# A change to a kernel

A Trainium2 kernel in raw Bass. Each change is traced through the code before it is run; then its result is given, and at the end why.

## The inputs

The reference program's inputs, by name, type and shape:

~~~text
x: float32 [32, 112, 512]
ctx_2048: float32 [32, 375, 512]
mask_BxS2_ik0: int32 [32, 375]
L0_attn_qkv: float32 [512, 1536]
L0_attn_o_proj: float32 [512, 512]
L0_attn_gamma: float32 [512]
L0_attn_beta: float32 [512]
L0_xattn_Wq: float32 [512, 512]
L0_xattn_bq: float32 [512]
L0_xattn_Wk: float32 [512, 512]
L0_xattn_bk: float32 [512]
L0_xattn_Wv: float32 [512, 512]
L0_xattn_bv: float32 [512]
L0_xattn_Wo: float32 [512, 512]
L0_xattn_bo: float32 [512]
L0_xattn_ln_gamma: float32 [512]
L0_xattn_ln_beta: float32 [512]
L0_xattn_residual_scale: float32 []
L0_ffn_w1: float32 [2048, 512]
L0_ffn_b1: float32 [2048]
L0_ffn_w2: float32 [512, 2048]
L0_ffn_b2: float32 [512]
~~~

## The kernel

This version passes the check below. Parts that the changes do not touch are left out, as marked.

~~~python
from contextlib import ExitStack
import concourse.bass as bass
from concourse import mybir
F32 = mybir.dt.float32
F32R = mybir.dt.float32r
BF16 = mybir.dt.bfloat16
I32 = mybir.dt.int32
ALU = mybir.AluOpType
ACT = mybir.ActivationFunctionType
AX_X = mybir.AxisListType.X
AX_XY = mybir.AxisListType.XY
B, S, D = 32, 112, 512
T = 375
TP = 376
P = 128
C = D // P
GB = 4
NG = B // GB
GT = GB * S
# ... lines 20 to 28 left out
ROUND = 12582912.0
# ... lines 30 to 37 left out
def wait(eng, sem, value):
    if isinstance(value, int) and value <= 0:
        return
    eng.wait_ge(sem, value)
def steps(eng, body, n, lead):
    for k in range(lead):
        body(k, k % 2, k // 2)
    with eng.Fori(lead // 2, (n - 2) // 2) as i:
# ... lines 46 to 49 left out
def span(start, n):
    return slice(start, start + n) if isinstance(start, int) else bass.ds(start, n)
class Names:
    def __init__(self, nc, ctx, tag):
        self.nc, self.ctx, self.tag = nc, ctx, tag
    def sb(self, name, shape, dt=F32):
        return self.ctx.enter_context(self.nc.sbuf_tensor(f"{self.tag}_{name}", shape, dt))
    def banks(self, name, n, dt=F32, width=512):
        return [self.ctx.enter_context(self.nc.psum_tensor(f"{self.tag}_{name}{i}", [P, width], dt)) for i in range(n)]
    def sem(self, name):
        if self.tag == "sa":
            LEFT.setdefault("counts", []).append(self.nc.alloc_semaphore(name=f"{self.tag}_{name}"))
            return LEFT["counts"][-1]
        return self.ctx.enter_context(self.nc.semaphore(f"{self.tag}_{name}"))
def row(ap, n=S):
    return ap.rearrange("(a d) -> a d", a=1).broadcast_to([n, ap.shape[0]])
def self_attention(nc, x, wqT, wkT, wvT, wo, gamma, beta, xwq, xbq, w1, w2, xw, ctxT, tokens, wraw, wA, wZ, wQ, w1q, w2q, sw1, sw2, x1_d, q_d):
    stays = ExitStack()
    s = Names(nc, stays, "left")
    xn = [s.sb(f"xn{i}", [P, C, GT], F32R) for i in range(2)]
    qraw, qb = s.sb("qraw", [P, C, D]), s.sb("qb", [P, 5, C, S])
    x1_out, q_out = s.sem("x1_out"), s.sem("q_out")
    LEFT.update(w2q=w2q, stays=stays, cx=[t[:, :, 0:TP] for t in xn], wo=(qraw, xw[2]), x1_out=x1_out, q_out=q_out, qb=qb)
    with ExitStack() as ctx:
        n = Names(nc, ctx, "sa")
        ident = n.sb("ident", [P, P])
        causal = n.sb("causal", [S, GB, S])
        half = n.sb("half", [P, GB])
# ... lines 78 to 87 left out
        xnT = n.sb("xnT", [P, C, GT])
        gT = n.sb("gT", [P, C, GT])
        qa = n.sb("qa", [P, 3, C, S])
        sc = n.sb("sc", [S, GB, S])
        pr = n.sb("pr", [S, GB, S])
        pT = n.sb("pT", [S, GB, S])
        nmax, rsum, rinv = n.sb("nmax", [S, GB]), n.sb("rsum", [S, GB]), n.sb("rinv", [S, GB])
        nbias = n.sb("nbias", [S, GB])
        st, mv, ve, rstd = (n.sb("st", [S, GB, 6]), n.sb("mv", [S, GB, 2]), n.sb("ve", [S, GB]), n.sb("rstd", [S, GB]))
        st1, mv1, ve1, rstd1 = (n.sb("st1", [P, GB, 6]), n.sb("mv1", [P, GB, 2]), n.sb("ve1", [P, GB]), n.sb("rstd1", [P, GB]))
# ... lines 98 to 121 left out
        x_v = x.rearrange("(g b) s d -> g s b d", b=GB)
# ... lines 123 to 125 left out
        LAST = NG - 1
# ... lines 127 to 132 left out
        def pieces(g):
            lo = g * GT % D
            n0 = min(GT, D - lo)
            return [(0, n0, lo)] + ([(n0, GT - n0, 0)] if n0 < GT else [])
        def batches(g):
            return slice(g // 2 * 8, g // 2 * 8 + 3) if g % 2 == 0 else slice(g // 2 * 8 + 3, g // 2 * 8 + 8)
        @block.sync
        def _(sp):
            for c in range(C):
                for k, w in enumerate((wqT, wkT)):
                    sp.dma_start(raw[k][:, c, :], w[:, c, :]).then_inc(w_in[c], 16)
            sp.dma_start(xh[0], x_v[0]).then_inc(x0_in, 16)
            for k, w in enumerate((wvT, wo)):
# ... lines 146 to 161 left out
            for g in range(NG):
                if g + 2 < NG:
                    sp.wait_ge(u_int, g + 2)
                    unit(g + 2)
                elif g + 2 == NG:
                    sp.wait_ge(u_int, NG)
# ... lines 168 to 185 left out
                if g + 2 < NG:
# ... lines 187 to 191 left out
            sp.wait_ge(x1_ok, tile0(NG))
            sp.dma_start(x1_t[:, tile0(LAST):tile0(NG), :], own[1][:, 0:tiles(LAST), :]).then_inc(x1_out, 16)
            for h in range(2):
                sp.wait_ge(q_ok, 4 * LAST + 2 * h + 2)
                half_q = slice(h * 2 * S, (h + 1) * 2 * S)
                sp.dma_start(q_v[:, batches(LAST), half_q], q_s[1][:, :, half_q]).then_inc(q_out, 16)
        @block.gpsimd
        def _(pool):
# ... lines 200 to 205 left out
            nc.gpsimd.affine_select(out=causal[:], in_=causal[:], compare_op=ALU.is_ge, fill=-3.0e38, base=0,
                                    pattern=[[0, GB], [-1, S]], channel_multiplier=1).then_inc(const_ok, 1)
            def norm(g):
                pool.wait_ge(ve_ok, g + 1)
                nc.gpsimd.tensor_tensor(rstd[:], ve[:], half[0:S, 0:GB], ALU.pow).then_inc(rstd_ok, 1)
# ... lines 211 to 214 left out
            for g in range(NG):
# ... lines 216 to 223 left out
        def _(act):
            def product_high(k):
                act.wait_ge(prod_done, k + 1)
                w = wA if k < 4 else wZ
                nc.scalar.copy(w[0][:, k % 4, :], bG[k][:, 0:D]).then_inc(prod_hi, 1)
            def queries(g, chunks=range(C)):
                for c in chunks:
# ... lines 231 to 234 left out
                    if g % 2 == 0:
                        nc.scalar.activation(qa[:, :, c, :], by_batch(bank[:, 0:3 * S]), ACT.Identity, bias=bq[:, c:c + 1])
                        end = nc.scalar.activation(qb[:, 0, c, 0:columns(g) - 3 * S], bank[:, 3 * S:columns(g)], ACT.Identity, bias=bq[:, c:c + 1])
                    else:
                        nc.scalar.activation(qb[:, 0, c, S - columns(g) + GT:S], bank[:, 0:columns(g) - GT], ACT.Identity, bias=bq[:, c:c + 1])
                        end = nc.scalar.activation(qb[:, 1:5, c, :], by_batch(bank[:, columns(g) - GT:columns(g)]), ACT.Identity, bias=bq[:, c:c + 1])
                    end.then_inc(q_ok, 1)
            def x1_high(g):
                for c in range(C):
# ... lines 244 to 246 left out
                    nc.scalar.copy(x1T[0][:, c, 0:columns(g)], bX[c][:, 0:columns(g)]).then_inc(x1hi_ok, 1)
            def unit(g, f):
                if g % 2 == 0:
                    act.wait_ge(u_turn, 2 * g + f + 1)
                    nc.scalar.copy(w1q[:, f, g // 2 * D:(g // 2 + 1) * D], bW[:, 0:D]).then_inc(u_ok, 1)
            def turned(g):
                for c in range(C):
# ... lines 254 to 257 left out
                    nc.scalar.activation(xnT[:, c, :], bX[c][:, 0:GT], ACT.Identity,
                                         bias=bet[:, c:c + 1], scale=gam[:, c:c + 1]).then_inc(xnT_ok, 1)
            def mixed(g):
                for c in range(C):
                    act.wait_ge(ut_done, 4 * g + c + 1)
                    nc.scalar.activation(gT[:, c, :], bX[c][:, 0:GT], ACT.Identity,
                                         bias=bet[:, c:c + 1], scale=gam[:, c:c + 1]).then_inc(u32_ok, 1)
                    for at, size, to in pieces(g):
                        high = nc.scalar.activation(u[0][:, c, to:to + size], bX[c][:, at:at + size], ACT.Identity,
                                                    bias=bet[:, c:c + 1], scale=gam[:, c:c + 1])
                    high.then_inc(uhi_ok, 1)
            def body(g):
                for c in range(C):
                    act.wait_ge(g_done, 4 * g + c + 1)
                    wait(act, ulo_ok, 4 * (g - 1) + c + 1)
                    nc.scalar.copy(gT[:, c, :], bM[c % 2][:, 0:GT]).then_inc(g_ok, 1)
# ... lines 274 to 281 left out
                for j in range(GB):
                    nc.scalar.activation(pr[:, j, :], sc[:, j, :], ACT.Exp, bias=nbias[:, j:j + 1], scale=ASCALE,
# ... lines 284 to 290 left out
                nc.scalar.copy(pT[:, :, :].rearrange("p b s -> p (b s)"), bP[0:S, 0:GT]).then_inc(pt_ok, 1)
# ... lines 292 to 304 left out
            for g in range(NG):
# ... lines 306 to 309 left out
            act.wait_ge(g_done, 4 * NG)
            nc.scalar.copy(xn[0][:, :, 0:TP], wraw[:, :, 0:TP]).then_inc(chi_ok, 1)
# ... lines 312 to 315 left out
        def _(dve):
# ... lines 317 to 321 left out
            def statistics(g):
# ... lines 323 to 326 left out
                for j in range(GB):
# ... lines 328 to 330 left out
                for j in range(GB):
                    nc.vector.bn_aggr(mv[:, j, :], st[:, j, :]).then_inc(stat, 1)
                dve.wait_ge(stat, 8 * g + 8)
                nc.vector.tensor_scalar(ve[:], mv[:, :, 1], EPS, None, ALU.add).then_inc(ve_ok, 1)
            def normalise(g):
                dve.wait_ge(rstd_ok, g + 1)
                for j in range(GB):
                    nc.vector.tensor_scalar(xh[g % 2][:, j, :], xh[g % 2][:, j, :], mv[:, j, 0:1], rstd[:, j:j + 1],
                                            ALU.subtract, ALU.mult).then_inc(xhat_ok, 1)
            def results(g):
                dve.wait_ge(r_in[g % 2], 16 * (g // 2 + 1))
                for k in range(tiles(g)):
# ... lines 343 to 345 left out
                    nc.vector.scalar_tensor_tensor(out=tile, in0=bM[k % 2][:, 0:D], scalar=0.5, in1=tile,
                                                   op0=ALU.mult, op1=ALU.add).then_inc(res_ok, 1)
                    dve.wait_ge(res_ok, i + 1)
                    nc.vector.bn_stats(st1[:, k, :], tile).then_inc(stat1, 1)
            def x1_moments(g):
# ... lines 351 to 355 left out
                nc.vector.tensor_scalar(ve1[:, 0:tiles(g)], mv1[:, 0:tiles(g), 1], EPS / 4, None, ALU.add).then_inc(ve1_ok, 1)
            def x1_norm(g):
                dve.wait_ge(rstd1_ok, g + 1)
                for k in range(tiles(g)):
                    tile = own[g % 2][:, k, :]
                    nc.vector.tensor_scalar(tile, tile, mv1[:, k, 0:1], rstd1[:, k:k + 1], ALU.subtract, ALU.mult).then_inc(x1_ok, 1)
# ... lines 362 to 374 left out
            def unit(g):
                par, pair = g % 2, g // 2
                nch = C if par == 0 else 1
                scale = sw1[:, pair * C:pair * C + C] if par == 0 else sw2[:, pair:pair + 1]
# ... lines 379 to 382 left out
                nc.vector.tensor_scalar(wstep[:, 0:nch], wmax[:, 0:nch], 1.0 / QMAX, QEPS, ALU.mult, ALU.max).then_inc(u_step, 1)
                dve.wait_ge(u_step, 3 * g + 2)
                nc.vector.tensor_copy(scale, wstep[:, 0:nch])
                nc.vector.reciprocal(winv[:, 0:nch], wstep[:, 0:nch]).then_inc(u_step, 1)
                dve.wait_ge(u_step, 3 * g + 3)
                for c in range(C):
                    k = c if par == 0 else 0
                    nc.vector.tensor_scalar(wraw[:, c, :], wraw[:, c, :], winv[:, k:k + 1], ROUND, ALU.mult,
                                            ALU.add).then_inc(u_round, 1)
                dve.wait_ge(u_round, 4 * g + 4)
                if par == 0:
                    wait(dve, u_turn, 4 * pair)
                    nc.vector.tensor_scalar(wint[:], flat, -ROUND, None, ALU.add).then_inc(u_int, 1)
                else:
                    nc.vector.tensor_scalar(w2q[:, :, pair * P:(pair + 1) * P], flat.rearrange("p (m i) -> p m i", m=M), -ROUND, None,
                                            ALU.add).then_inc(u_int, 1)
# ... lines 399 to 411 left out
            def body(g):
# ... lines 413 to 418 left out
                else:
                    dve.wait_ge(g_done, 4 * NG)
# ... lines 421 to 425 left out
                nc.vector.tensor_tensor(sc[:].rearrange("p b s -> p (b s)"), bS[0:S, 0:GT],
                                        causal[:].rearrange("p b s -> p (b s)"), ALU.add).then_inc(sc_ok, 1)
# ... lines 428 to 430 left out
                nc.vector.tensor_scalar(nbias[:], nmax[:], -ASCALE, None, ALU.mult).then_inc(nb_ok, 1)
# ... lines 432 to 436 left out
                for j in range(GB):
                    nc.vector.tensor_scalar(pr[:, j, :], pr[:, j, :], rinv[:, j:j + 1], None, ALU.mult).then_inc(pn_ok, 1)
# ... lines 439 to 460 left out
            for g in range(NG):
# ... lines 462 to 472 left out
        def _(pe):
            def product(out, lhs, rhs, done, late=None):
                order = [(c, k) for c in range(C) for k in range(3)] if late is None else [(c, k) for k in range(3) for c in range(C)]
                for i, (c, k) in enumerate(order):
# ... lines 477 to 479 left out
                    mm = nc.tensor.matmul(out, lhs(l, c), rhs(r, c), start=i == 0, stop=i == len(order) - 1)
# ... lines 481 to 535 left out
            def turned(g):
                pe.wait_ge(xhat_ok, 4 * g + 4)
                for c in range(C):
# ... lines 539 to 544 left out
                    for j in range(GB):
                        mm = nc.tensor.transpose(bX[c][:, j * S:(j + 1) * S], xh[g % 2][:, j, c * P:(c + 1) * P], ident[0:S, 0:S])
                    mm.then_inc(tx_done, 1)
            def mixed(g):
                pe.wait_ge(pt_ok, g + 1)
                for c in range(C):
# ... lines 551 to 554 left out
                    for j in range(GB):
                        mm = nc.tensor.matmul(bX[c][:, j * S:(j + 1) * S], xh[g % 2][:, j, c * P:(c + 1) * P], pT[:, j, :], start=True, stop=True)
                    mm.then_inc(ut_done, 1)
            def body(g):
                pe.wait_ge(xlo_ok, 4 * g + 4)
                for c in range(C):
# ... lines 561 to 570 left out
                    product(bM[c % 2][:, 0:GT], lambda l, k: wA[l][:, k, c * P:(c + 1) * P],
# ... lines 572 to 578 left out
                for j in range(GB):
# ... lines 580 to 597 left out
                for j in range(GB):
# ... lines 599 to 621 left out
            for g in range(NG):
# ... lines 623 to 629 left out
def cross_attention(nc, ctxT, maskT, craw, w, bk, bv, bo, ln_gamma, ln_beta, rscale, x1_d, q_d, x2_d, x2_first, amax):
    later = ExitStack()
    x2_out = [later.enter_context(nc.semaphore(f"left_x2_out{p}")) for p in range(2)]
    LEFT.update(later=later, x2_out=x2_out)
    with ExitStack() as ctx:
# ... lines 635 to 696 left out
        def _(sp):
# ... lines 698 to 710 left out
            sp.wait_ge(x1_out, 16 * NG)
            sp.dma_start(wraw_o[:], xwo).then_inc(wo_in, 16)
            sp.wait_ge(q_out, 16 * (NG + 1))
            def body(b, par, pair):
# ... lines 715 to 724 left out
                if isinstance(b, int) and b == B - 2:
                    sp.dma_start(x2_first[:], x2_d[0:GB].rearrange("b s d -> s b d")).then_inc(first_in, 16)
# ... lines 727 to 731 left out
        def _(pool):
# ... lines 733 to 739 left out
            def x1_beta(t):
# ... lines 741 to 743 left out
                nc.gpsimd.tensor_tensor(x1[t % 2][:], x1[t % 2][:], bet[:], ALU.add).then_inc(x1b_ok, 1)
# ... lines 745 to 750 left out
            def body(b, par, pair):
                tail = tile_of(b - 1)
                for h in range(C):
                    if h == 3 and tail is not None and not last(b):
                        norm2(tail)
                    if not (last(b) and h >= 2):
                        pool.wait_ge(pr_ok, 12 * b + 3 * h + 3)
                        wait(pool, ps_ok, 4 * b + h)
                        nc.gpsimd.tensor_tensor(psum01[:], third(h, 0), third(h, 1), ALU.add).then_inc(p01_ok, 1)
                        pool.wait_ge(p01_ok, 4 * b + h + 1)
                        wait(pool, sum_done, 4 * b + h - 1)
                        nc.gpsimd.tensor_tensor(psum[h % 2][:], psum01[:], third(h, 2), ALU.add).then_inc(ps_ok, 1)
# ... lines 763 to 772 left out
        def _(act):
            def split_high(b, par):
# ... lines 775 to 777 left out
                nc.scalar.copy(cx[par][0], craw).then_inc(chi_ok, 1)
            act.wait_ge(bk_in, 16 * NFIRST)
            def keys(b, m):
                act.wait_ge(k_done, 4 * b + m + 1)
                nc.scalar.activation(kf[:, m, :], bKV[0][:, 0:TP], ACT.Identity, bias=bkt[:, m:m + 1]).then_inc(k_ok, 1)
            def values(b, par, t):
# ... lines 784 to 786 left out
                nc.scalar.copy(v[par][:, t, :], bKV[1][0:TW, 0:D]).then_inc(v_ok, 1)
# ... lines 788 to 791 left out
            def body(b, par, pair):
                for h in range(C):
# ... lines 794 to 797 left out
                    nc.scalar.activation(pr[h][:], bSC[0:TW, :, 0:TC * S], ACT.Exp, scale=XSCALE).then_inc(exp_ok, 1)
# ... lines 799 to 809 left out
            for i, ints, bank in w2_blocks:
                act.wait_ge(w2_turn, i + 1)
                nc.scalar.copy(ints, bank.rearrange("p (m o) -> p m o", m=M2)).then_inc(w2_ok, 1)
        @block.vector
        def _(dve):
# ... lines 815 to 820 left out
            nc.vector.tensor_scalar(keep[:], keep[:], 0.5, E50, ALU.is_gt, ALU.mult).then_inc(top_ok, 1)
# ... lines 822 to 825 left out
            nc.vector.tensor_tensor(rs2[:], rs[:], rs[:], ALU.mult).then_inc(top_ok, 1)
# ... lines 827 to 832 left out
            def attended(b, h):
# ... lines 834 to 838 left out
                nc.vector.tensor_tensor(at[:], bank[:, 0:S], rinv[:], ALU.mult).then_inc(at_ok, 1)
# ... lines 840 to 842 left out
                for lo, size, to in pieces(b):
                    hi = nc.vector.tensor_scalar(cT[0][:, h, to:to + size], at[:, lo:lo + size], bvt[:, h:h + 1], None, ALU.add)
                hi.then_inc(cthi_ok, 1)
                dve.wait_ge(cthi_ok, s + 1)
                for lo, size, to in pieces(b):
                    low = nc.vector.scalar_tensor_tensor(out=cT[1][:, h, to:to + size], in0=at[:, lo:lo + size], scalar=bvt[:, h:h + 1],
                                                         in1=cT[0][:, h, to:to + size].bitcast(F32), op0=ALU.add, op1=ALU.subtract)
                low.then_inc(ctlo_ok, 1)
            def tail1(t, mv=mv, st=st):
                if t == 0:
                    dve.wait_ge(small_in, 16 * NSMALL)
                    dve.wait_ge(q_out, 16 * (NG + 1))
                dve.wait_ge(o_done, t + 1)
                nc.vector.tensor_tensor(dl, bKV[1][:, 0:D], bot[:], ALU.add).then_inc(dl_ok, 1)
# ... lines 857 to 862 left out
                nc.vector.tensor_scalar(ve[:], mv[:, 1:2], rs2[:, 0:1], EPS, ALU.mult, ALU.add).then_inc(ve_ok, 1)
                nc.vector.scalar_tensor_tensor(out=dl, in0=dl, scalar=mv[:, 0:1], in1=gam[:], op0=ALU.subtract,
                                               op1=ALU.mult).then_inc(y_ok, 1)
            def tail2(t):
                dve.wait_ge(rstd_ok, t + 1)
                nc.vector.tensor_tensor(rr[:], rstd[:], rs[:], ALU.mult).then_inc(rr_ok, 1)
# ... lines 869 to 871 left out
                nc.vector.scalar_tensor_tensor(out=x1[t % 2][:], in0=dl, scalar=rr[:, 0:1], in1=x1[t % 2][:], op0=ALU.mult,
                                               op1=ALU.add).then_inc(y2_ok, 1)
# ... lines 874 to 879 left out
                nc.vector.tensor_scalar(ve2[:], mv[:, 1:2], EPS, None, ALU.add).then_inc(ve2_ok, 1)
            def tail3(t):
                dve.wait_ge(rstd2_ok, t + 1)
                nc.vector.tensor_scalar(x1[t % 2][:], x1[t % 2][:], mv[:, 0:1], rstd2[:, 0:1], ALU.subtract, ALU.mult).then_inc(x2_ok, 1)
# ... lines 884 to 929 left out
        def _(pe):
            def keys(b, par, m):
                wait(pe, k_ok, 4 * b + m)
                for c in range(C):
                    for k, (l, r) in enumerate(PASSES):
# ... lines 935 to 937 left out
            def values(b, par, t):
# ... lines 939 to 942 left out
                for c in range(C):
                    for k, (l, r) in enumerate(PASSES):
# ... lines 945 to 947 left out
            def output(b, chunks=range(C)):
                t = tile_of(b)
                own = slice(t % CR * P, t % CR * P + P)
# ... lines 951 to 957 left out
                for c in chunks:
                    if last(b):
                        pe.wait_ge(ctlo_ok, 4 * b + c + 1)
                    for k, (l, r) in enumerate(PASSES):
# ... lines 962 to 996 left out
            def body(b, par, pair):
                for h in range(C):
# ... lines 999 to 1003 left out
                    for t in range(TC):
                        for j in range(NJ):
                            own = slice(j * HD, (j + 1) * HD)
# ... lines 1007 to 1028 left out
                    if h >= 2 and not last(b):
                        values(b + 1, 1 - par, h - 2)
            every(body)
            attend(B - 1, 1, C - 2)
            sums(B - 1, C - 2)
            output(B - 1, range(0, 2))
            attend(B - 1, 1, C - 1)
            sums(B - 1, C - 1)
            output(B - 1, range(2, C))
            pe.wait_ge(const_ok, 4)
            pe.wait_ge(exp_ok, C * B)
            for i, ints, bank in w2_blocks:
                wait(pe, w2_ok, i - NJ + 1)
                for m in range(M2):
                    mm = nc.tensor.transpose(bank[:, m * P:(m + 1) * P], ints[:, m, :], identb[:])
                mm.then_inc(w2_turn, 1)
    LEFT["stays"].close()
def ffn(nc, w1q, w2q, sw1, sw2, b1, b2, x2_d, x2_first, amax, h_d, out):
    with ExitStack() as ctx:
        n = Names(nc, ctx, "ff")
        HALF = RES * GT
        hr = n.sb("hr", [P, M, HALF])
        Q4, M2 = M // 4, M // 2
        hs = n.sb("hs", [P, 2, Q4 * GT])
        TU = UT * P
        NU = B * S // TU
        NUH = HALF // TU
        acc = [w1q[:, p, :].bitcast(F32).rearrange("p (j d) -> p j d", j=UT) for p in range(3)]
        MA = 10
        PIECES = ((0, 1), (1, 2), (2, 4), (4, 8), (8, 12), (12, 16))
        ident, identf, ones = n.sb("ident", [P, P], BF16), n.sb("identf", [P, P]), n.sb("ones", [P, P])
        xt1 = n.sb("xt1", [P, GB, D])
        xt = [x2_first, xt1[0:S]]
        xr = [xt1[:, UT * p:UT * p + UT, :] for p in range(2)]
        xqs = n.sb("xqs", [P, GB * D], BF16)
        xq = xqs[0:S].rearrange("s (b d) -> s b d", b=GB)
        xqT = [n.sb(f"xqT{p}", [P, C, GT], BF16) for p in range(2)]
        hq = n.sb("hq", [P, 2, M, TU], BF16)
        W = Q4 * GT
        hqf = hq[:].rearrange("p u m t -> p (u m t)")
        ring = [hqf[:, 0:2 * W].bitcast(F32), hqf[:, 2 * W:4 * W].bitcast(F32), hs[:, 0, :], hs[:, 1, :]]
        b1t, b2t, s2 = n.sb("b1", [P, M]), n.sb("b2", [P, D]), n.sb("s2", [P, D])
        diag = s2[:].rearrange("p (c q) -> p c q", c=C)
        s1x = n.sb("s1x", [P, M])
        xm = n.sb("xm", [P, 4])
        spread = n.sb("spread", [P, P])
        hm, hx = n.sb("hm", [P, NG * 4 + 2]), n.sb("hx", [P, 4])
        warm = n.sb("warm", [P, 1])
        magic, minus, half = n.sb("magic", [P, 1]), n.sb("minus", [P, 1]), n.sb("half", [P, GB])
        both = xqs[:].bitcast(F32)
        y = [both[:, 0:D], both[:, D:2 * D]]
        st, mv, ve, rstd = n.sb("st", [P, UT, 6]), n.sb("mv", [P, UT, 2]), n.sb("ve", [P, UT]), n.sb("rstd", [P, 3, UT])
        nmean, shift = n.sb("nmean", [P, UT]), n.sb("shift", [P, 3, UT])
        bF = n.banks("bF", 8)
        turn = [bF[4 + k][:].bitcast(BF16) for k in range(C)]
        small_in, b2_in, x_in = n.sem("small_in"), n.sem("b2_in"), [n.sem(f"x_in{p}") for p in range(2)]
        zero_ok, const_ok = n.sem("zero_ok"), n.sem("const_ok")
# ... lines 1086 to 1094 stand in the diff
        q_used, x2_in = n.sem("q_used"), [n.sem(f"x2_in{p}") for p in range(2)]
        y_ok, y2_ok, st_ok, mv_ok, ve_ok, rstd_ok, o_ok, o_out = (n.sem("y_ok"), n.sem("y2_ok"), n.sem("st_ok"), n.sem("mv_ok"),
                                                                   n.sem("ve_ok"), n.sem("rstd_ok"), n.sem("o_ok"), [n.sem(f"o_out{p}") for p in range(3)])
        x2b_ok, pow_ok, o_last = n.sem("x2b_ok"), n.sem("pow_ok"), n.sem("o_last")
        block = ctx.enter_context(nc.Block())
        x_v = x2_d.rearrange("(g b) s d -> g s b d", b=GB)
        xr_v = x2_d.rearrange("b s d -> (b s) d").rearrange("(u j p) d -> u p j d", j=UT, p=P)
        out_v = out.rearrange("b s d -> (b s) d").rearrange("(u j p) d -> u p j d", j=UT, p=P)
        h_v = h_d.rearrange("g k p w -> (g k p w)").rearrange("(p m t) -> p m t", p=P, m=M)
        def last(g):
            return isinstance(g, int) and g == NG - 1
        def round_tokens(eng, on, g, par):
            wait(eng, x_in[par], 8 * (g - par) + (16 if par else 0))
            for j in range(GB):
# ... lines 1109 to 1115 stand in the diff
            return hr[:, lo:hi, i * TU:(i + 1) * TU]
        def narrowed(eng, u):
            eng.wait_ge(hq_ok[0], u + len(PIECES))
            wait(eng, hq_ok[1], u)
        def groups(eng, body, start, stop):
            for g in range(start, min(start + 2, stop)):
                body(g, g % 2)
            if stop - start > 4:
                with eng.Fori(start // 2 + 1, stop // 2) as g:
                    body(g * 2, 0)
                    body(g * 2 + 1, 1)
            else:
                for g in range(start + 2, stop):
                    body(g, g % 2)
# ... lines 1130 to 1138 stand in the diff
                sp.dma_start(xt[par][:], x_v[g]).then_inc(x_in[par], 16)
            def spill(g, par):
                for k in range(4):
                    sp.wait_ge(h_ok, M * g + Q4 * (k + 1))
                    sp.dma_start(h_v[:, Q4 * k:Q4 * (k + 1), (g - RES) * GT:(g - RES + 1) * GT],
                                 ring[k].rearrange("p (m t) -> p m t", m=Q4)).then_inc(h_out[k], 16)
                    if k == 0 and g + 2 < NG:
                        load_x(g + 2, par)
            load_x(1, 1)
            sp.dma_start(b1t[:], b1).then_inc(small_in, 16)
            sp.dma_start(b2t[:], row(b2, P)).then_inc(b2_in, 16)
            for g in range(2, RES + 2):
                load_x(g, g % 2)
# ... lines 1152 to 1158 stand in the diff
            def hidden_back(i):
                u, k = divmod(i, 4)
                if k == 0:
                    narrowed(sp, u)
                own = (slice(None), slice(Q4 * k, Q4 * (k + 1)), slice(u * TU, (u + 1) * TU))
                sp.dma_start(hr[own], h_v[own]).then_inc(h_in[u], 16)
            sent = 0
            for u in range(NU):
                wait(sp, y2_ok, UT * (u - 1))
                sp.dma_start(xr[u % 2], xr_v[u]).then_inc(x2_in[u % 2], 16)
                if u >= 3:
                    results(u - 3)
                while sent < min(4 * NUH, (5 * u + 6) // 2):
                    hidden_back(sent)
                    sent += 1
            results(NU - 3)
            results(NU - 2)
            for j in range(UT):
                sp.wait_ge(o_last, j + 1)
                sp.dma_start(out_v[NU - 1][:, j], acc[(NU - 1) % 3][:, j]).then_inc(o_out[(NU - 1) % 3], 16)
            for p in range(3):
                sp.wait_ge(o_out[p], 16 * len(range(p, NU, 3)) + (16 * (UT - 1) if p == (NU - 1) % 3 else 0))
        @block.gpsimd
        def _(pool):
            for i, t in enumerate((identf, ident)):
                nc.gpsimd.memset(t[:], 0.0).then_inc(zero_ok, 1)
                pool.wait_ge(zero_ok, i + 1)
                nc.gpsimd.affine_select(out=t[:], in_=t[:], compare_op=ALU.not_equal, fill=1.0, base=0,
                                        pattern=[[-1, P]], channel_multiplier=1).then_inc(const_ok, 1)
                if i == 0:
                    nc.gpsimd.memset(magic[:], ROUND).then_inc(const_ok, 1)
                    nc.gpsimd.memset(minus[:], -ROUND).then_inc(const_ok, 1)
            nc.gpsimd.memset(ones[:], 1.0).then_inc(const_ok, 1)
# ... lines 1192 to 1198 stand in the diff
                pool.wait_ge(x2_in[u % 2], 16 * (u // 2) + 16)
                for j in range(UT):
                    nc.gpsimd.tensor_tensor(xr[u % 2][:, j, :], xr[u % 2][:, j, :], b2t[:], ALU.add).then_inc(x2b_ok, 1)
            def norm(u):
                pool.wait_ge(ve_ok, u + 1)
                wait(pool, o_ok, UT * (u - 2))
                nc.gpsimd.tensor_scalar(nmean[:], mv[:, :, 0], -1.0, None, ALU.mult).then_inc(pow_ok, 1)
                nc.gpsimd.tensor_tensor(rstd[:, u % 3, :], ve[:], half[:, 0:UT], ALU.pow).then_inc(pow_ok, 1)
                pool.wait_ge(pow_ok, 2 * u + 2)
                nc.gpsimd.tensor_tensor(shift[:, u % 3, :], nmean[:], rstd[:, u % 3, :], ALU.mult).then_inc(rstd_ok, 1)
            def norm_last(u, j):
                pool.wait_ge(ve_ok, u + j + 1)
                if j == 0:
                    pool.wait_ge(o_ok, UT * (u - 2))
                nc.gpsimd.tensor_tensor(rstd[:, u % 3, j:j + 1], ve[:, j:j + 1], half[:, 0:1], ALU.pow).then_inc(rstd_ok, 1)
            pool.wait_ge(b2_in, 16)
            biased(0)
            for u in range(NU):
                if u < NU - 1:
                    biased(u + 1)
                    norm(u)
                else:
                    for j in range(UT):
                        norm_last(u, j)
        @block.scalar
        def _(act):
# ... lines 1225 to 1237 stand in the diff
                act.wait_ge(LEFT["x2_out"][p], 8 * (B * S // P))
            def hidden(g, par, where):
                for k in range(4):
                    for m in range(Q4):
                        i = k * Q4 + m
                        act.wait_ge(h_done, M * g + i + 1)
                        if m == 0 and where is None:
                            wait(act, h_out[k], 16 * (g - RES))
                            wait(act, hm_ok, 4 * (g - 1) + k + 1 if g > RES else 0)
                        dst = hr[:, i, span(g * GT, GT)] if where else ring[k][:, m * GT:(m + 1) * GT]
                        nc.scalar.activation(dst, bF[i % 4][:, 0:GT], ACT.Gelu, bias=b1t[:, i:i + 1],
                                             scale=s1x[:, i:i + 1]).then_inc(h_ok, 1)
            groups(act, lambda g, par: hidden(g, par, True), 0, RES)
            groups(act, lambda g, par: hidden(g, par, None), RES, NG)
            def normalised(u):
                act.wait_ge(rstd_ok, u + 1)
                for j in range(UT):
                    nc.scalar.activation(acc[u % 3][:, j, :], acc[u % 3][:, j, :], ACT.Identity, bias=shift[:, u % 3, j:j + 1],
                                         scale=rstd[:, u % 3, j:j + 1]).then_inc(o_ok, 1)
            act.wait_ge(row_done, 1)
            nc.scalar.copy(s2[:], bF[0][:, 0:D]).then_inc(row_ok, 1)
            act.wait_ge(hsc_ok, 2)
            for lo, hi in PIECES:
                h = hidden_part(0, lo, hi)
                nc.scalar.activation(h, h, ACT.Identity, bias=magic[:, 0:1], scale=hx[:, 3:4]).then_inc(hrnd_ok, 1)
            for k in range(2):
                act.wait_ge(h_out[k], 16 * (NG - RES))
            for u in range(1, NU):
                if u >= NUH:
                    act.wait_ge(h_in[u - NUH], 16 * 4)
                for lo, hi in ((0, MA), (MA, M)):
                    h = hidden_part(u, lo, hi)
                    nc.scalar.activation(h, h, ACT.Identity, bias=magic[:, 0:1], scale=hx[:, 3:4]).then_inc(hrnd_ok, 1)
                act.wait_ge(hrnd_ok, len(PIECES) + 2 * u)
                wait(act, q_used, 2 * (u - 2) + 2)
                nc.scalar.activation(hq[:, u % 2, MA:M, :], hidden_part(u, MA, M), ACT.Identity, bias=minus[:, 0:1]).then_inc(hq_ok[1], 1)
                if u >= 3:
                    normalised(u - 3)
            normalised(NU - 3)
            normalised(NU - 2)
        @block.vector
        def _(dve):
            nc.vector.tensor_reduce(xm[0:S, 0:1], amax[:], AX_X, ALU.max).then_inc(xm_ok, 1)
            dve.wait_ge(xm_ok, 1)
            nc.vector.tensor_copy(spread[0:S, :], xm[0:S, 0:1].broadcast_to([S, P])).then_inc(xsp_ok, 1)
            dve.wait_ge(xt_all, 1)
            nc.vector.tensor_reduce(xm[:, 1:2], bF[0][:, 0:S], AX_X, ALU.max).then_inc(xm_ok, 1)
            dve.wait_ge(xm_ok, 2)
            nc.vector.tensor_scalar(xm[:, 2:3], xm[:, 1:2], 1.0 / QMAX, QEPS, ALU.mult, ALU.max).then_inc(xs_ok, 1)
            dve.wait_ge(xs_ok, 1)
            nc.vector.reciprocal(xm[:, 3:4], xm[:, 2:3]).then_inc(xs_ok, 1)
            dve.wait_ge(xs_ok, 2)
            def absmax(g, par, where):
                for k in range(4):
                    if where:
                        dve.wait_ge(h_ok, M * g + Q4 * (k + 1))
                        nc.vector.tensor_reduce(hm[:, span(4 * g + k, 1)], hr[:, Q4 * k:Q4 * (k + 1), span(g * GT, GT)],
                                                AX_XY, ALU.max, apply_absolute_value=True).then_inc(hm_ok, 1)
                    src = ring[k]
                    ends = () if where else (2, 3, 4) if last(g) and k == 3 else (Q4,)
                    for i, (lo, hi) in enumerate(zip((0,) + ends, ends)):
                        dve.wait_ge(h_ok, M * g + Q4 * k + hi)
                        nc.vector.tensor_reduce(hm[:, span(4 * g + k + i, 1)], src[:, lo * GT:hi * GT], AX_X,
                                                ALU.max, apply_absolute_value=True).then_inc(hm_ok, 1)
                    if k == 1 and not last(g):
                        tokens(g + 1, 1 - par)
            def tokens(g, par):
                wait(dve, h_done, M * (g - 1))
# ... lines 1306 to 1320 stand in the diff
            groups(dve, lambda g, par: absmax(g, par, True), 0, RES)
            groups(dve, lambda g, par: absmax(g, par, None), RES, NG)
            dve.wait_ge(hm_ok, 4 * NG + 2)
            nc.vector.tensor_reduce(hx[:, 0:1], hm[:], AX_X, ALU.max).then_inc(xm_ok, 1)
            dve.wait_ge(xm_ok, 3)
            nc.vector.tensor_copy(spread[:], hx[:, 0:1].broadcast_to([P, P])).then_inc(hsp_ok, 1)
            dve.wait_ge(ht_all, 1)
            nc.vector.tensor_reduce(hx[:, 1:2], bF[1][:, 0:P], AX_X, ALU.max).then_inc(hall_ok, 1)
            dve.wait_ge(hall_ok, 1)
            nc.vector.tensor_scalar(hx[:, 2:3], hx[:, 1:2], 1.0 / QMAX, QEPS, ALU.mult, ALU.max).then_inc(hsc_ok, 1)
            dve.wait_ge(hsc_ok, 1)
            nc.vector.reciprocal(hx[:, 3:4], hx[:, 2:3]).then_inc(hsc_ok, 1)
            for k in range(2):
                dve.wait_ge(h_out[k], 16 * (NG - RES))
            def narrow(u):
                if u == 0:
                    for i, (lo, hi) in enumerate(PIECES):
                        dve.wait_ge(hrnd_ok, i + 1)
                        nc.vector.tensor_scalar(hq[:, 0, lo:hi, :], hidden_part(0, lo, hi), -ROUND, None,
                                                ALU.add).then_inc(hq_ok[0], 1)
                    return
                dve.wait_ge(hrnd_ok, len(PIECES) + 2 * u - 1)
                wait(dve, q_used, 2 * (u - 2) + 2)
                nc.vector.tensor_scalar(hq[:, u % 2, 0:MA, :], hidden_part(u, 0, MA), -ROUND, None, ALU.add).then_inc(hq_ok[0], 1)
            def residual(u, j):
                i = UT * u + j
                dve.wait_ge(q_used, i + 1)
                wait(dve, y2_ok, i - 1)
                nc.vector.tensor_tensor(y[j], bF[i % 8][:, 0:D], s2[:], ALU.mult).then_inc(y_ok, 1)
                dve.wait_ge(x2b_ok, i + 1)
                dve.wait_ge(y_ok, i + 1)
                wait(dve, o_out[u % 3], 16 * (u // 3))
                nc.vector.tensor_tensor(acc[u % 3][:, j, :], y[j], xr[u % 2][:, j, :], ALU.add).then_inc(y2_ok, 1)
                dve.wait_ge(y2_ok, i + 1)
                nc.vector.bn_stats(st[:, j, :], acc[u % 3][:, j, :]).then_inc(st_ok, 1)
            def statistics(u, lo, hi):
                dve.wait_ge(st_ok, UT * u + hi)
                wait(dve, rstd_ok, u)
                for j in range(lo, hi):
                    nc.vector.bn_aggr(mv[:, j, :], st[:, j, :]).then_inc(mv_ok, 1)
                dve.wait_ge(mv_ok, UT * u + hi)
                nc.vector.tensor_scalar(ve[:, lo:hi], mv[:, lo:hi, 1], EPS, None, ALU.add).then_inc(ve_ok, 1)
            narrow(0)
            dve.wait_ge(row_ok, 1)
            nc.vector.tensor_scalar(s2[:], s2[:], hx[:, 2:3], None, ALU.mult).then_inc(hsc_ok, 1)
            narrow(1)
            dve.wait_ge(hsc_ok, 3)
            for u in range(NU - 1):
                residual(u, 0)
                residual(u, 1)
                statistics(u, 0, UT)
                if u + 2 < NU:
                    narrow(u + 2)
            for j in range(UT):
                residual(NU - 1, j)
                statistics(NU - 1, j, j + 1)
            for j in range(UT):
                dve.wait_ge(rstd_ok, NU + j)
                nc.vector.tensor_scalar(acc[(NU - 1) % 3][:, j, :], acc[(NU - 1) % 3][:, j, :], mv[:, j, 0:1], rstd[:, (NU - 1) % 3, j:j + 1],
                                        ALU.subtract, ALU.mult).then_inc(o_last, 1)
        @block.tensor
        def _(pe):
            pe.wait_ge(const_ok, 1)
# ... lines 1384 to 1414 stand in the diff
            pe.wait_ge(xsp_ok, 1)
            nc.tensor.transpose(bF[0][:, 0:S], spread[0:S, :], identf[0:S, 0:S]).then_inc(xt_all, 1)
            pe.wait_ge(const_ok, 6)
            turned_first()
            groups(pe, layer1, 0, NG - 2)
            layer1(NG - 2, 0)
            layer1(NG - 1, 1)
            pe.wait_ge(h_ok, M * NG - 3)
            pe.wait_ge(diag_ok, C)
            for c in range(C):
                mm = nc.tensor.matmul(bF[0][:, c * P:(c + 1) * P], ones[:], diag[:, c, :], start=True, stop=True)
            mm.then_inc(row_done, 1)
            pe.wait_ge(h_ok, M * NG)
            pe.wait_ge(hsp_ok, 1)
            nc.tensor.transpose(bF[1][:, 0:P], spread[:], identf[:]).then_inc(ht_all, 1)
            def part(u, j, lo, hi):
                for m in range(lo, hi):
                    mm = nc.tensor.matmul(bF[(UT * u + j) % 8][:, 0:D], hq[:, u % 2, m, j * P:(j + 1) * P], w2q[:, m, :],
                                          start=m == 0, stop=m == M - 1)
                if hi == M:
                    mm.then_inc(q_used, 1)
            pe.wait_ge(row_ok, 1)
            pe.wait_ge(hall_ok, 1)
            for i, (lo, hi) in enumerate(PIECES):
                pe.wait_ge(hq_ok[0], i + 1)
                for j in range(UT):
                    part(0, j, lo, hi)
            for u in range(1, NU):
                wait(pe, y_ok, UT * (u - 4) + UT)
                narrowed(pe, u)
                for j in range(UT):
                    part(u, j, 0, M)
def build(nc, a, out):
    x1_d = nc.dram_tensor("x1_scratch", [B, S, D], F32, kind="Internal").ap()
    q_d = nc.dram_tensor("q_scratch", [2, B, P, C, S], F32, kind="Internal").ap()
    x2_d = nc.dram_tensor("x2_scratch", [B, S, D], F32, kind="Internal").ap()
    h_d = nc.dram_tensor("h_scratch", [NG - RES, 4, P, M // 4 * GT], F32, kind="Internal").ap()
    weight = lambda ctx, name: [ctx.enter_context(nc.sbuf_tensor(f"{name}{i}", [P, C, D], F32R)) for i in range(2)]
    with ExitStack() as whole:
        w1q, w2q, sw1, sw2, amax = (whole.enter_context(nc.sbuf_tensor(name, shape, dt)) for name, shape, dt in (
            ("w1q", [P, C, HID], BF16), ("w2q", [P, M, D], BF16), ("sw1", [P, M], F32), ("sw2", [P, C], F32),
            ("amax", [S, B], F32)))
        tokens = whole.enter_context(nc.sbuf_tensor("tokens", [S, GB, D], F32))
        with ExitStack() as attention:
            wA, wZ, wQ = weight(attention, "wA"), weight(attention, "wZ"), weight(attention, "wQ")
            wraw = attention.enter_context(nc.sbuf_tensor("wraw", [P, C, D], F32))
            self_attention(nc, a["x"], a["wqT"], a["wkT"], a["wvT"], a["wo"], a["gamma"], a["beta"], a["xwq"], a["xbq"],
                           a["w1"], a["w2"], (a["xwk"], a["xwv"], a["xwo"]), a["ctxT"], tokens, wraw, wA, wZ, wQ, w1q, w2q, sw1, sw2, x1_d, q_d)
            cross_attention(nc, a["ctxT"], a["maskT"], wraw[:, :, 0:TP], {"k": wA, "v": wZ, "o": wQ}, a["xbk"], a["xbv"], a["xbo"],
                            a["ln_gamma"], a["ln_beta"], a["rscale"], x1_d, q_d, x2_d, tokens, amax)
        ffn(nc, w1q, w2q, sw1, sw2, a["b1"], a["b2"], x2_d, tokens, amax, h_d, out)
def kernel(**inputs):
    import numpy as np
    import concourse.bacc as bacc
    from concourse.bass_utils import run_bass_kernel_spmd
    def chunked(w):
# ... lines 1471 to 1501 left out
~~~

## The check

Each version is built for the chip and then run in the instruction-level simulator with its race detector on. The run must end, and the outputs must be finite and agree with the reference within bounds. A version can fail by a data race, a semaphore race, a deadlock, NaN or inf, wrong values, a read of memory that it has not written, or a refusal by the build. The simulator fills memory that was never written with NaN and refuses most reads of bytes that still belong to an earlier tile.

## Change 1, to the kernel above

~~~diff
--- before.py
+++ after.py
@@ -1086,9 +1086,10 @@
         xm_ok, xsp_ok, xt_all, xs_ok = n.sem("xm_ok"), n.sem("xsp_ok"), n.sem("xt_all"), n.sem("xs_ok")
         diag_ok, row_done, row_ok = n.sem("diag_ok"), n.sem("row_done"), n.sem("row_ok")
         xra_ok, xr_ok, xq_ok, xt_done, xqT_ok = n.sem("xra_ok"), n.sem("xr_ok"), n.sem("xq_ok"), n.sem("xt_done"), n.sem("xqT_ok")
-        xqa_ok, xqTa_ok = n.sem("xqa_ok"), n.sem("xqTa_ok")
-        FIRST = ((0, slice(0, D)), (1, slice(0, D)), (2, slice(0, D // 2)))
-        OTHER = ((3, slice(0, D)), (2, slice(D // 2, D)))
+        wide_ok, xqTa_ok = n.sem("wide_ok"), n.sem("xqTa_ok")
+        FIRST = ((0, slice(0, GT)), (1, slice(0, GT)), (2, slice(0, GT // 2)))
+        OTHER = ((3, slice(0, GT)), (2, slice(GT // 2, GT)))
+        wide = [hs[:, c // 2, c % 2 * GT:(c % 2 + 1) * GT] for c in range(C)]
         h_done, h_ok, hm_ok, h_out = n.sem("h_done"), n.sem("h_ok"), n.sem("hm_ok"), [n.sem(f"h_out{k}") for k in range(4)]
         hsp_ok, ht_all, hall_ok, hsc_ok = n.sem("hsp_ok"), n.sem("ht_all"), n.sem("hall_ok"), n.sem("hsc_ok")
         h_in, hrnd_ok, hq_ok = [n.sem(f"h_in{i}") for i in range(NUH)], n.sem("hrnd_ok"), [n.sem(f"hq_ok{i}") for i in range(2)]
@@ -1109,7 +1110,7 @@
                 on.tensor_scalar(xt[par][:, j, :], xt[par][:, j, :], xm[0:S, 3:4], ROUND, ALU.mult, ALU.add).then_inc(xr_ok, 1)
             wait(eng, xt_done, 4 * g)
             for j in range(GB):
-                eng.wait_ge(xr_ok, 4 * g + j)
+                eng.wait_ge(xr_ok, 4 * (g - 1) + j + 1)
                 on.tensor_scalar(xq[:, j, :], xt[par][:, j, :], -ROUND, None, ALU.add).then_inc(xq_ok, 1)
         def hidden_part(u, lo, hi):
             i = u % NUH
@@ -1130,9 +1131,9 @@
         @block.sync
         def _(sp):
             def load_x(g, par):
-                wait(sp, xq_ok, 4 * (g - 1))
+                wait(sp, xq_ok, 4 * (g - 2))
                 if g == 2:
-                    sp.wait_ge(xqa_ok, len(OTHER))
+                    sp.wait_ge(xt_done, C)
                 if g == NG - 1:
                     for p in range(2):
                         sp.wait_ge(LEFT["x2_out"][p], 8 * (B * S // P))
@@ -1152,7 +1153,7 @@
             groups(sp, spill, RES, NG)
             for k in range(4):
                 sp.wait_ge(h_out[k], 16 * (NG - RES))
-            sp.wait_ge(xq_ok, 4 * NG)
+            sp.wait_ge(xq_ok, 4 * (NG - 1))
             def results(u):
                 sp.wait_ge(o_ok, UT * u + UT)
                 sp.dma_start(out_v[u], acc[u % 3]).then_inc(o_out[u % 3], 16)
@@ -1192,7 +1193,7 @@
             nc.gpsimd.memset(half[:], -0.5).then_inc(const_ok, 1)
             pool.wait_ge(const_ok, 6)
             pool.wait_ge(xs_ok, 3)
-            pool.wait_ge(xq_ok, 4)
+            pool.wait_ge(xqT_ok, 4)
             for g in range(1, NG):
                 round_tokens(pool, nc.gpsimd, g, g % 2)
             def biased(u):
@@ -1225,13 +1226,11 @@
             act.wait_ge(const_ok, 3)
             nc.scalar.activation(warm[:], magic[:], ACT.Gelu)
             act.wait_ge(xs_ok, 2)
-            for i, (j, cols) in enumerate(OTHER):
-                nc.scalar.activation(xt[0][:, j, cols], xt[0][:, j, cols], ACT.Identity, bias=magic[0:S, 0:1], scale=xm[0:S, 3:4]).then_inc(xra_ok, 1)
+            for i, (c, cols) in enumerate(OTHER):
+                act.wait_ge(xt_done, c + 1)
+                nc.scalar.activation(wide[c][:, cols], (bF[3] if c == 2 else bF[4 + c])[:, cols], ACT.Identity, bias=magic[:, 0:1], scale=xm[:, 3:4]).then_inc(xra_ok, 1)
                 act.wait_ge(xra_ok, i + 1)
-                nc.scalar.activation(xq[:, j, cols], xt[0][:, j, cols], ACT.Identity, bias=minus[0:S, 0:1]).then_inc(xqa_ok, 1)
-            for c in range(2, C):
-                act.wait_ge(xt_done, c + 1)
-                nc.scalar.copy(xqT[0][:, c, :], turn[c][:, 0:GT]).then_inc(xqTa_ok, 1)
+                nc.scalar.activation(xqT[0][:, c, cols], wide[c][:, cols], ACT.Identity, bias=minus[:, 0:1]).then_inc(xqTa_ok, 1)
             act.wait_ge(small_in, 16)
             act.wait_ge(xs_ok, 3)
             for p in range(2):
@@ -1306,15 +1305,12 @@
                 for c in range(C):
                     dve.wait_ge(xt_done, 4 * g + c + 1)
                     nc.vector.tensor_copy(xqT[par][:, c, :], turn[c][:, 0:GT]).then_inc(xqT_ok, 1)
-            for j, cols in FIRST:
-                nc.vector.tensor_scalar(xt[0][:, j, cols], xt[0][:, j, cols], xm[0:S, 3:4], ROUND, ALU.mult, ALU.add).then_inc(xr_ok, 1)
-            for i, (j, cols) in enumerate(FIRST):
-                dve.wait_ge(xr_ok, i + 1)
-                nc.vector.tensor_scalar(xq[:, j, cols], xt[0][:, j, cols], -ROUND, None, ALU.add).then_inc(xq_ok, 2 if i == 2 else 1)
+            for i, (c, cols) in enumerate(FIRST):
+                dve.wait_ge(xt_done, c + 1)
+                nc.vector.tensor_scalar(wide[c][:, cols], bF[4 + c][:, cols], xm[:, 3:4], ROUND, ALU.mult, ALU.add).then_inc(wide_ok, 1)
+                dve.wait_ge(wide_ok, i + 1)
+                nc.vector.tensor_scalar(xqT[0][:, c, cols], wide[c][:, cols], -ROUND, None, ALU.add).then_inc(xqT_ok, 2 if i == 2 else 1)
             nc.vector.tensor_scalar(s1x[:], sw1[:], xm[:, 2:3], None, ALU.mult).then_inc(xs_ok, 1)
-            for c in range(2):
-                dve.wait_ge(xt_done, c + 1)
-                nc.vector.tensor_copy(xqT[0][:, c, :], turn[c][:, 0:GT]).then_inc(xqT_ok, 3 if c else 1)
             dve.wait_ge(const_ok, 6)
             for c in range(C):
                 nc.vector.tensor_scalar(diag[:, c, :], identf[:], sw2[:, c:c + 1], None, ALU.mult).then_inc(diag_ok, 1)
@@ -1384,31 +1380,30 @@
             def turn_block(c, j):
                 return nc.tensor.transpose(turn[c][:, j * S:(j + 1) * S], xq[:, j, c * P:(c + 1) * P], ident[0:S, 0:S])
             def turned(g):
-                pe.wait_ge(xq_ok, 4 * g + 4)
+                pe.wait_ge(xq_ok, 4 * g)
                 pe.wait_ge(xqT_ok, 4 * g)
                 for c in range(C):
                     for j in range(GB):
                         mm = turn_block(c, j)
                     mm.then_inc(xt_done, 1)
             def turned_first():
-                for j, sem, count in ((0, xq_ok, 1), (1, xq_ok, 2), (3, xqa_ok, 1), (2, xq_ok, 4)):
-                    pe.wait_ge(sem, count)
-                    if j == 2:
-                        pe.wait_ge(xqa_ok, len(OTHER))
-                    for c in range(C):
-                        mm = turn_block(c, j)
-                        if j == 2:
-                            mm.then_inc(xt_done, 1)
+                for c in range(C):
+                    for j in range(GB):
+                        mm = nc.tensor.transpose((bF[3] if c == 2 and j >= GB // 2 else bF[4 + c])[:, j * S:(j + 1) * S], xt[0][:, j, c * P:(c + 1) * P], identf[0:S, 0:S])
+                    mm.then_inc(xt_done, 1)
             def layer1(g, par):
                 early = isinstance(g, int) and g == 0
                 if not early:
                     pe.wait_ge(xqT_ok, 4 * g + 4)
                 for m in range(M):
                     wait(pe, h_ok, M * g + m - 3)
-                    for c in range(C):
+                    order = (0, 3, 1, 2) if early and m == 0 else range(C)
+                    for i, c in enumerate(order):
                         if early and m == 0:
-                            pe.wait_ge(xqT_ok if c < 2 else xqTa_ok, (1, 4, 1, 2)[c])
-                        mm = nc.tensor.matmul(bF[m % 4][:, 0:GT], w1q[:, c, m * P:(m + 1) * P], xqT[par][:, c, :], start=c == 0, stop=c == C - 1)
+                            pe.wait_ge(xqTa_ok if c == 3 else xqT_ok, (1, 2, 4, 1)[c])
+                            if c == 2:
+                                pe.wait_ge(xqTa_ok, 2)
+                        mm = nc.tensor.matmul(bF[m % 4][:, 0:GT], w1q[:, c, m * P:(m + 1) * P], xqT[par][:, c, :], start=i == 0, stop=i == C - 1)
                     mm.then_inc(h_done, 1)
                     if m == 11 and not last(g):
                         turned(g + 1)
~~~

### Trace

**1. The hunks, in order.**
- 1086: `xqa_ok` is dropped and `wide_ok` added. `FIRST` and `OTHER` now index chunk `c` and token columns (GT = 448). `wide[c]` is a view of `hs`.
- 1109: the `xr_ok` wait becomes `4*(g-1)+j+1`.
- 1130: `load_x` waits for `xq_ok` at `4*(g-2)`, and at g = 2 for `xt_done` 4.
- 1152: the final SP wait on `xq_ok` becomes 28.
- 1192: the Pool start gate becomes `xqT_ok` 4.
- 1225: ACT reads `bF[7]` and `bF[3]`, then writes `wide` and `xqT[0]`.
- 1306: DVE reads `bF[4..6]`, then writes `wide` and `xqT[0]`. The `turn` copies of group 0 are removed.
- 1384: `turned` waits for `xq_ok` `4*g`. `turned_first` transposes fp32 `xt[0]` directly. `layer1` at m = 0 uses order (0, 3, 1, 2).

**2. Where the transposes land.** Each block takes a [112, 128] fp32 input and writes [128, 112] at columns `j*S`.
- c = 0 fills `bF[4][:, 0:448]`, c = 1 fills `bF[5]`, c = 3 fills `bF[7]`.
- c = 2 puts j = 0, 1 in `bF[6][:, 0:224]` and j = 2, 3 in `bF[3][:, 224:448]`.

448 fp32 values are 1792 bytes, inside one 2 KiB bank. Input, `identf` and output are all fp32, and `const_ok` 6 covers `identf`. Does a reader touch unwritten columns? DVE takes `bF[6][:, 0:224]` and ACT takes `bF[3][:, 224:448]`. Both are exactly the written halves.

**3. Bank collisions at the start.** The Trainium skill, "PSUM — Partial Sum Buffer", states that two engines on one bank and quadrant collide even when both only read, and that matmuls complete in program order. So the one increment after j = 3 also covers j = 0..2.
- DVE reads bank 4 after `xt_done` 1, bank 5 after 2, bank 6 after 3. At those times PE's transposes write only later banks (5, then 6 and 3, then 7).
- ACT reads bank 7 after `xt_done` 4 and then bank 3, when all transposes are finished.
- DVE may still be reducing `bF[0]` during these transposes, and bank 0 is not among their targets.

The sets {4, 5, 6} and {7, 3} are disjoint.

**4. Reuse of those banks.** Can `layer1` at m = 3 overwrite `bF[3]` while ACT reads it? Its `h_ok` wait is 0 and is skipped. At m = 0, however, PE ran `pe.wait_ge(xqTa_ok, 2)`. That increment follows `act.wait_ge(xra_ok, 2)`, which marks the end of the read of `bF[3]`.

m = 0 writes `bF[0]` after `xqT_ok` 1, and DVE reaches that increment only after `xm_ok` 2 has closed its read of `bF[0]`. `turned(1)` rewrites banks 4 to 7 after `xqT_ok` 4, which covers banks 4 to 6 through `wide_ok` 3. `xqTa_ok` 1 covers bank 7.

**5. Operands of the first matmuls.** `xqT_ok` runs 1, 2, 4 and `xqTa_ok` runs 1, 2. The tuple `(1, 2, 4, 1)[c]` gives:
- c = 0: `xqT_ok` 1.
- c = 3: `xqTa_ok` 1.
- c = 1: `xqT_ok` 2.
- c = 2: `xqT_ok` 4 for columns 0:224, plus `xqTa_ok` 2 for columns 224:448.

No wait asks for the skipped value 3. `start=i == 0` falls on the first issued matmul, so the bank's bits are cleared once. For other m the order is `range(C)` and i equals c. `tokens(1)` raises `xqT_ok` to 8, which matches `4*g+4` at g = 1. At g = 7 the count is 32.

**6. `wide` inside `hs`.** `PIECES` ends at 16, so M = 16, Q4 = 4 and each row of `hs` holds 1792 values. The highest column used is 896.

Both engines write before they read, with `wide_ok` or `xra_ok` in between. On `wide[2]` they use disjoint halves. `hs` is next written as `ring[2]` and `ring[3]` by the Gelu, each write after an `h_done` wait. Every `h_done` increment follows PE's waits on `xqT_ok` 4 and `xqTa_ok` 2, so the reads of `wide` have ended by then.

**7. Scalars widened to 128 partitions.** Is `xm[:, 3:4]` written on partitions 112 to 127? `xm[:, 1:2]` is reduced from `bF[0][:, 0:S]` on all partitions, and columns 2 and 3 follow from it. Both engines wait for `xs_ok` 2. `magic` and `minus` are [P, 1] memsets behind `const_ok` 3. Each instruction has at most one PSUM input and an SBUF output. The arithmetic is elementwise with one scale, so rounding after the transpose gives integers from the same formula, stored in bf16 as before.

**8. `xr_ok` and `xq_ok` recounted.** Only Pool increments them now.
- Group g raises both from `4(g-1)` to `4g`. The waits on `xr_ok` are 1..4 at g = 1, 13..16 at g = 4 and 25..28 at g = 7, each naming its own tile's increment.
- `turned(g)` waits for 4, 16 and 28 at those groups, which is the whole of `xq` for group g.
- Pool rewrites `xq` after `xt_done` `4g`. At g = 2 that is 8, the end of `turned(1)`.
- The final SP wait of 28 is the total, so it is reached, and it guards `xr`, which overlays `xt1`.

**9. `load_x`.** g = 1 and g = 2 give −4 and 0, which `wait` skips. For g = 2 the only earlier reader of `xt[0]` is now PE, and `sp.wait_ge(xt_done, C)` covers it. g = 3 waits for 4, the end of group 1's reads of `xt[1]`. g = 7 waits for 20, the end of group 5. From g = 3 on these are the events that the old counts named, shifted by four.

**10. The moved read of `x2_first`.** The wait on `first_in` is in lines that are left out. The old DVE read had passed only `xm_ok`, `xt_all` and `xs_ok`, a chain that runs through `const_ok` 1, `xsp_ok` and PE's first transpose. PE's new read comes after `pe.wait_ge(xsp_ok, 1)`, `const_ok` 6 and that transpose, so it inherits the same history from DVE, Pool and PE.

**11. Removed blocks and progress.** The waits on `xqa_ok` are gone, and the name no longer occurs in the printed `ffn`. The removed copies carried `xt_done` waits, which the new loops repeat.

Is there a cycle? `turned_first` needs only `xsp_ok` and `const_ok`. DVE and ACT need `xs_ok` 2 and `xt_done`. Pool needs `xs_ok` 3 and `xqT_ok` 4, both from DVE without Pool's rounding. `turned(1)` then gets `xq_ok` 4 from Pool, whose `xt_done` 4 is already met. `tokens(2)` rewrites `xqT[0]` after `h_done` 16, which follows ACT's writes through PE's waits. One semaphore is swapped for another and no memory is added.

**12. Weighing.** No certain or possible fault came out of the printed lines. The riskiest new access is ACT's read of `bF[3]`, which `layer1` reuses at m = 3 with no wait of its own. It is closed by `pe.wait_ge(xqTa_ok, 2)` at m = 0. The remaining doubt is the unprinted wait on `first_in`. The version is expected to pass.

Verdict before the run: it passes the check (chance of passing: 88 in 100).

### Result

The version passed the check. It also gave the right result on a Trainium2 chip.

## Why change 1 passed

A near version failed with a data race:

~~~text
PsumBankConflict: PSUM bank conflict (core 0): Activation READ(ff_bF6) and the earlier DVE READ(ff_bF6) both use PSUM bank 6, partitions 0-31, and nothing orders them: the earlier instruction is DVE instruction #1915 and engine Activation is only synchronized with DVE instructions through #1910.
[cut]
~~~

From that version to this one:

~~~diff
--- before.py
+++ after.py
@@ -1229,5 +1229,5 @@
             for i, (c, cols) in enumerate(OTHER):
                 act.wait_ge(xt_done, c + 1)
-                nc.scalar.activation(wide[c][:, cols], bF[4 + c][:, cols], ACT.Identity, bias=magic[:, 0:1], scale=xm[:, 3:4]).then_inc(xra_ok, 1)
+                nc.scalar.activation(wide[c][:, cols], (bF[3] if c == 2 else bF[4 + c])[:, cols], ACT.Identity, bias=magic[:, 0:1], scale=xm[:, 3:4]).then_inc(xra_ok, 1)
                 act.wait_ge(xra_ok, i + 1)
                 nc.scalar.activation(xqT[0][:, c, cols], wide[c][:, cols], ACT.Identity, bias=minus[:, 0:1]).then_inc(xqTa_ok, 1)
@@ -1390,5 +1390,5 @@
                 for c in range(C):
                     for j in range(GB):
-                        mm = nc.tensor.transpose(bF[4 + c][:, j * S:(j + 1) * S], xt[0][:, j, c * P:(c + 1) * P], identf[0:S, 0:S])
+                        mm = nc.tensor.transpose((bF[3] if c == 2 and j >= GB // 2 else bF[4 + c])[:, j * S:(j + 1) * S], xt[0][:, j, c * P:(c + 1) * P], identf[0:S, 0:S])
                     mm.then_inc(xt_done, 1)
             def layer1(g, par):
~~~

The weak point is chunk c = 2, whose 448 token columns are split between two engines. `FIRST` gives DVE columns 0:224 and `OTHER` gives ACT columns 224:448. DVE's read waits for `xt_done` to reach 3, ACT's comes after its earlier wait for 4 (chunk 3), and no semaphore orders one read against the other.

In the near version all four blocks of c = 2 went into `bF[4 + c]`, bank 6, and ACT read `bF[4 + c][:, cols]`. The message names that pair: Activation READ(ff_bF6) against an earlier DVE READ(ff_bF6), with nothing ordering them. The deciding rule comes from the Trainium skill, "PSUM — Partial Sum Buffer": two engines on one bank and quadrant at once collide, reads against reads and disjoint columns included. The message agrees with it.

The passing version transposes into `bF[3] if c == 2 and j >= GB // 2 else bF[4 + c]`, and ACT reads `bF[3] if c == 2 else bF[4 + c]`. DVE then reads banks 4, 5, 6 and ACT reads banks 7, 3.

Bank 3 is rewritten at m = 3 of `layer1`, where the `h_ok` wait is 0 and skipped. `pe.wait_ge(xqTa_ok, 2)` at m = 0 comes after ACT's read and orders that write. Removing this wait was not run.

The trace in hindsight. Step 3 decided it: DVE's banks {4, 5, 6} and ACT's banks {7, 3} are disjoint, under the read-against-read rule. Step 4 closed the reuse of `bF[3]`.

Step 10 rested on left-out lines, since the wait on `first_in` is not printed. The pass with the race detector settles that PE's read of `xt[0]` is ordered in the simulator, and the chip run gave the right result. Step 6 inferred M = 16 from `PIECES`, because M is defined in left-out lines.

To carry over. When a change splits the evacuation of one PSUM result between VectorE and ScalarE by columns, list the bank each engine reads: disjoint columns of one bank and quadrant still collide unless a semaphore orders the reads. If one half moves to another bank, check which wait orders that bank's next matmul write after the read.
